# A change to a kernel

A Trainium2 kernel in raw Bass. Each change is traced through the code before it is run; then its result is given, and at the end why.

## The inputs

From the reference program:

~~~python
kernel_name = 'mk_flamingo_gated_d2_seqx_r8_9b69f9'
~~~

The reference program's inputs, by name, type and shape:

~~~text
x: float32 [32, 64, 128]
ctx_1024: float32 [32, 64, 128]
g_xattn: float32 [2]
g_ffn: float32 [2]
L0_xattn_Wq: float32 [128, 128]
L0_xattn_bq: float32 [128]
L0_xattn_Wk: float32 [128, 128]
L0_xattn_bk: float32 [128]
L0_xattn_Wv: float32 [128, 128]
L0_xattn_bv: float32 [128]
L0_xattn_Wo: float32 [128, 128]
L0_xattn_bo: float32 [128]
L0_ffn_Wr: float32 [128, 8]
L0_ffn_W1: float32 [8, 128, 512]
L0_ffn_b1: float32 [8, 512]
L0_ffn_W2: float32 [8, 512, 128]
L0_ffn_b2: float32 [8, 128]
L1_xattn_Wq: float32 [128, 128]
L1_xattn_bq: float32 [128]
L1_xattn_Wk: float32 [128, 128]
L1_xattn_bk: float32 [128]
L1_xattn_Wv: float32 [128, 128]
L1_xattn_bv: float32 [128]
L1_xattn_Wo: float32 [128, 128]
L1_xattn_bo: float32 [128]
L1_ffn_w_gate: float32 [352, 128]
L1_ffn_w_up: float32 [352, 128]
L1_ffn_w_down: float32 [128, 352]
~~~

## The kernel

This version passes the check below. Parts that the changes do not touch are left out, as marked.

~~~python
from contextlib import ExitStack
import numpy as np
import concourse.bass as bass
from concourse import mybir
F32 = mybir.dt.float32
I32 = mybir.dt.int32
ALU = mybir.AluOpType
ACT = mybir.ActivationFunctionType
AX = mybir.AxisListType.X
P = 128
B, S, D = 32, 64, 128
TILES = B * S // P
H, HD = 16, 8
E, FF, TOPK = 8, 512, 2
# ... lines 15 to 20 left out
G4 = TILES // 4
PAIRS = TILES // 2
# ... lines 23 to 27 left out
WEXP = FF + FC * D + FC
DFT = 32
SPARE = RPT
ROWS = B + SPARE
RADIX = 64
FAR = 3.0e38
RPC = 4
CODES = SLOTS // RPC
CODE_MAX = RADIX ** RPC - 1
# ... lines 37 to 44 stand in the diff
    ("iota_t", S), ("dft_g", 2 * P), ("wo1", D), ("idft_o", P), ("bo1", D),
]
COL = {}
_n = 0
for _name, _w in _COLS:
# ... lines 50 to 56 stand in the diff
    def at(self, base):
        self.base, self.n = base, 0
    def did(self, ins):
# ... lines 60 to 72 left out
def build(nc, a):
    with ExitStack() as ctx:
        def sb(name, cols, dt=F32):
# ... lines 76 to 78 left out
        xt = sb("xt", [ROWS * S])
        ctxS = sb("ctxT", [ROWS * S])
        ctxN = sb("ctxN", [TILES, D])
        par = sb("par", [NPAR])
# ... lines 83 to 85 left out
        ps = ctx.enter_context(nc.psum_tensor("ps", [P, 8, 512], F32))
# ... lines 87 to 91 left out
        def carve(start, *shape):
            return shaped(region[:, start:start + int(np.prod(shape))], shape)
# ... lines 94 to 98 left out
        def pc(name, parts=P):
            lo, hi = COL[name]
            return par[0:parts, lo:hi]
        def tile(v, t):
            return v[:, t, :] if isinstance(t, int) else v[:, bass.ds(t, 1), :].rearrange("p a d -> p (a d)")
        ctxT = shaped(ctxS[:, 0:B * S], (B, S))
        acc = shaped(ctxS[:], (ROWS, S))
        qT, kT = carve(0, B, S), carve(2048, B, S)
        kbd = [carve(4096 * (1 + i), 8, 8 * S) for i in range(2)]
        ssub = [carve(12288 + 1024 * i, H, S) for i in range(2)]
        pr = [carve(14336 + 1024 * i, H * S) for i in range(2)]
        pT = [carve(16384 + 1024 * i, 8, P) for i in range(2)]
        vbd = carve(18432, B, 8, 2 * (HD + 1))
# ... lines 112 to 117 stand in the diff
        kf, vf = carve(0, B, 2, DFT), carve(4096, B, 2, DFT)
        ctxF = carve(8192, TILES * P)
        wbuf = [carve(10240 + WEXP * i, WEXP) for i in range(4)] + [carve(25472 + WEXP * i, WEXP) for i in range(2)]
        hg = [carve(14352 + RPT * S * FC * i, FC, RPT * S) for i in range(3)]
        xg = [carve(16400 + RPT * S * i, RPT * S) for i in range(4)]
        wB = carve(17424, SLOTS)
        NW = 2 * MT * P + MLP
        NB_W = NW // BLK
        wnat, wv, wm, wd_ = (carve(19712 + NW * i, NW) for i in range(4))
# ... lines 127 to 143 left out
        tg, b64 = sm(4), sm(3, 8)
# ... lines 145 to 148 left out
        oh, mem, wt, wtT = sm(2, E), sm(E), sm(E), sm(B)
        tcol, tend, base2, rank = sm(NCOL), sm(MOE_TILES), sm(E), sm(E)
        slot_t, slot_k, ohs, ohb, ohw = sm(2, E), sm(2), sm(2, SLOTS), sm(SLOTS), sm(SLOTS)
        pk, pk1, packed, experts = sm(SLOTS), sm(CODES), sm(CODES).bitcast(I32), sm(MOE_TILES).bitcast(I32)
        v8, s4 = sm(2, 8), sm(2)
        bo1g = sm(D)
        wmx, wsc, win = sm(NB_W), sm(NB_W), sm(NB_W)
        xmx, xsc, xin = ([sm(4 * D // BLK) for _ in range(2)] for _ in range(3))
        NH = MLP // BLK
# ... lines 158 to 164 stand in the diff
        cf_done cf_used kv_done kv_used bias64_ready
        w0 w1 w2 w3 w4 w5 xg_done h_done hg_done y2_done acc_done
        wsc_ready wabs_ready wv_ready wm_ready wq_ready wq_tr wq_used bo_scaled bo_added
        x2_tr x2_done xn_c xn_c_late xf_done xf_used q_done pp_done hs_done hs_read hs_turned cf_ready corr_done corr_read
        dve_c lead_ready lead_exp lags_ready lags_turned gx_ready g_done of_done of_ready
# ... lines 170 to 176 stand in the diff
        ln = {"pool": 0}
        def ln_stats(dve, st, g0, g1):
            for t in range(g0, g1):
                st.did(dve.bn_stats(stats[:, t, :], x[:, t, :]))
            st.settle()
            for t in range(g0, g1):
                st.did(dve.bn_aggr(mv[:, t, :], stats[:, t, :]))
            st.settle()
            dve.tensor_scalar(negmean[:, g0:g1], mv[:, g0:g1, 0], -1.0, None, ALU.mult).then_inc(m["ve_ready"], 1)
            dve.tensor_scalar(ve[:, g0:g1], mv[:, g0:g1, 1], EPS, None, ALU.add).then_inc(m["ve_ready"], 1)
# ... lines 187 to 194 left out
        def powers(pool, g0, g1):
            ln["pool"] += 1
            pool.wait_ge(m["ve_ready"], 2 * ln["pool"])
            pool.tensor_tensor(rstd[:, g0:g1], ve[:, g0:g1], pc("half")[:, g0:g1], ALU.pow).then_inc(m["pow_done"], 1)
            pool.wait_ge(m["pow_done"], ln["pool"])
            pool.tensor_tensor(shift[:, g0:g1], negmean[:, g0:g1], rstd[:, g0:g1], ALU.mult).then_inc(m["rstd_ready"], 1)
# ... lines 201 to 209 left out
        def fp4_shrunk(eng, out, src, inv):
            return eng.scalar_tensor_tensor(out, src, 1.0 - 2.0 ** -24, inv, ALU.mult, ALU.mult)
        def fp4_off(eng, out, mag, z):
            return eng.scalar_tensor_tensor(out, mag, 1.5, z, ALU.max, ALU.subtract)
        def fp4_round(eng, st, v, mag, diff):
            st.step(fp4_off(eng, diff, mag, v))
            return fp4_off(eng, diff, mag, diff)
        def fp4_unscale(eng, diff, sc, nblk, out):
            return eng.tensor_tensor(blocks(out), blocks(diff), spread(sc, nblk), ALU.mult)
# ... lines 219 to 229 stand in the diff
                sp.dma_start(wall[:, e, :], a["wall"][e]).then_inc(m["ld_wall"], 16)
            sp.wait_ge(m["x1_done"], TILES)
            sp.dma_start(wnat, a["ffn"]).then_inc(m["ld_ffn"], 16)
            sp.wait_ge(m["ld_wall"], 16 * E)
            sp.wait_ge(m["experts_ready"], 1)
            def feed(j):
                e = sp.value_load(experts[0:1, j:j + 1], min_val=0, max_val=E - 1)
                if j >= 6:
                    sp.wait_ge(m["y2_done"], j - 5)
                sp.dma_start(wbuf[j % 6], wall[:, bass.ds(e, 1), :].rearrange("p a w -> p (a w)")).then_inc(w_sem[j % 6], 16)
# ... lines 240 to 242 left out
            for q in range(PAIRS):
                sp.wait_ge(m["x4_done"], q + 1)
                sp.dma_start(out[q], x[:, 2 * q:2 * q + 2, :]).then_inc(m["out_done"], 16)
# ... lines 246 to 256 stand in the diff
                pool.tensor_copy(bvrep, pc("bv_col")[:, H:H + 1].broadcast_to([P, P])).then_inc(m["bias_rows"], 1)
                pool.tensor_copy(borow, pc("ident")[:, H:H + 1].broadcast_to([P, P])).then_inc(m["bias_rows"], 1)
            def head_blocks(g):
                pool.wait_ge(m["rope_sum"], g + 1)
                pool.wait_ge(m["s_done"], 4 * (g - 1))
                cols = kT[:, 8 * g:8 * g + 8, :].rearrange("p b s -> p (b s)")
# ... lines 263 to 272 stand in the diff
                if r == 3:
                    bias_rows()
            def bias_added(g):
                pool.wait_ge(m["xn_a_late" if g >= 2 else "xn_a"], 4 * (g % 2) + 4)
# ... lines 277 to 286 stand in the diff
            powers(pool, 8, 12)
            powers(pool, 12, 15)
            powers(pool, 15, 16)
            pool.wait_ge(m["tr2_used"], G4)
            pool.wait_ge(m["packed_ready"], 1)
            def gather(first, last):
                for i in range(first, last):
                    code = pool.value_load(packed[0:1, i:i + 1], min_val=0, max_val=CODE_MAX)
                    rows = [((code // RADIX ** k) % RADIX).with_bounds(min_val=0, max_val=ROWS - 1) for k in range(RPC)]
                    for j in (2 * i, 2 * i + 1):
                        if j >= 4:
                            pool.wait_ge(m["h_done"], j - 3)
                        for k in range(RPT):
                            b = rows[RPT * (j % 2) + k]
                            pool.tensor_copy(xg[j % 4][:, S * k:S * k + S], xt[:, bass.ds(b * S, S)]).then_inc(m["xg_done"], 1)
            gather(0, 6)
            pool.wait_ge(m["wsc_ready"], 1)
            pool.tensor_tensor(blocks(wv), blocks(wnat), spread(win, NB_W), ALU.mult).then_inc(m["wv_ready"], 1)
            gather(6, 7)
            pool.wait_ge(m["wabs_ready"], 1)
            pool.tensor_tensor(blocks(wm), blocks(wm), spread(win, NB_W), ALU.mult).then_inc(m["wm_ready"], 1)
            gather(7, 8)
            pool.wait_ge(m["wm_ready"], 1)
            pool.tensor_scalar(wm, wm, FINE, 1.5, ALU.mult, ALU.max).then_inc(m["wm_ready"], 1)
# ... lines 311 to 324 left out
            def values_added(q):
                pool.wait_ge(m["of_done"], 2 * q + 2)
                pool.tensor_tensor(of1[:, 2 * q:2 * q + 2, :], of1[:, 2 * q:2 * q + 2, :], of2[:, 2 * q:2 * q + 2, :],
                                   ALU.add).then_inc(m["of_ready"], 1)
            def x_unscale(g):
                pool.wait_ge(m["xd_done"], g + 1)
                fp4_unscale(pool, qd[g % 2], xsc[g % 2], 4 * D // BLK, qv[g % 2]).then_inc(m["xq_done"], 1)
# ... lines 332 to 348 left out
        def _(act):
            def preload(function):
                act.activation(spare, pc("gate")[:, 0:1], function).then_inc(m["preloaded"], 1)
                preloads.append(function)
                act.wait_ge(m["preloaded"], len(preloads))
            preloads = []
            act.wait_ge(m["ld_par"], 16)
            act.activation(tg, pc("gate"), ACT.Tanh).then_inc(m["gates"], 1)
            def values_kept(r):
                act.wait_ge(m["v_done"], r + 1)
                for half in range(2):
# ... lines 360 to 362 left out
                    act.copy(vbd[rows, 4 * r:4 * r + 4, :, lo:lo + HD], src).then_inc(m["v_used"], 1)
            def x_transposed(g):
                act.wait_ge(m["tr1"], g + 1)
                act.copy(xt[:, 512 * g:512 * g + 512], ps[:, 6 + g % 2, :]).then_inc(m["tr1_used"], 1)
            act.wait_ge(m["vbd_zero"], 2)
            act.wait_ge(m["vbd_half"], 2)
            for r in range(4):
                values_kept(r)
# ... lines 371 to 390 stand in the diff
            def probs_turned(t):
                for half in range(2):
                    act.wait_ge(m["tp_done"], 2 * t + (half + 1))
                    act.copy(pT[t % 2][:, 4 * half:4 * half + 4, :].rearrange("p a c -> p (a c)"),
                             ps[:, 4 + half, :]).then_inc(m["pt_done"], 1)
            def output_turned(t):
                act.wait_ge(m["at_done"], t + 1)
                act.copy(anT[t % 2], ps[:, 6 + t % 2, 2 * P:3 * P]).then_inc(m["at_copied"], 1)
            def context_turned(g):
                act.wait_ge(m["cf_done"], g + 1)
                act.copy(ctxF[:, 512 * g:512 * g + 512], ps[:, CTX_BANK[g], :]).then_inc(m["cf_used"], 1)
            def tokens_turned(g):
                act.wait_ge(m["tr2"], g + 1)
                act.copy(xt[:, 512 * g:512 * g + 512], ps[:, g, :]).then_inc(m["tr2_used"], 1)
            def kv_turned(n):
# ... lines 406 to 416 stand in the diff
                    tokens_turned(0)
                if 11 <= t < 15:
                    normalise(act, 2 * (t - 11), 2 * (t - 11) + 2, m["xn_b"], 3)
            output_turned(TILES - 1)
            tokens_turned(1)
            tokens_turned(2)
            normalise(act, 12, TILES - 1, m["xn_b"], 5)
            context_turned(0)
            tokens_turned(3)
            context_turned(1)
# ... lines 427 to 436 stand in the diff
                for c in range(FC):
# ... lines 438 to 444 stand in the diff
                    act.wait_ge(m["ld_ffn"], 16)
                    act.activation(wm, wnat, ACT.Abs).then_inc(m["wabs_ready"], 1)
            preload(ACT.Exp)
            def weights_turned(g):
                act.wait_ge(m["wq_tr"], g + 1)
                dst = wdT.rearrange("p c d -> p (c d)") if g == 2 else wguT[:, MT * P * g:MT * P * (g + 1)]
                act.copy(dst, ps[:, 2 + g % 2, 0:MT * P]).then_inc(m["wq_used"], 1)
            def x_turned(g):
                act.wait_ge(m["xf_done"], g + 1)
                act.copy(xf[:, 512 * g:512 * g + 512], ps[:, 2 * (g % 2), :]).then_inc(m["xf_used"], 1)
            def sums_read(k):
# ... lines 456 to 458 left out
                act.copy(cfs.rearrange("p k c -> p (k c)"), ps[:, 4 + k, :]).then_inc(m["hs_read"], 1)
            def sums_turned(k):
# ... lines 461 to 463 left out
                act.copy(cfT.rearrange("p n c -> p (n c)"), ps[:, 6, 0:2 * P]).then_inc(m["cf_ready"], 1)
# ... lines 465 to 473 left out
            def y1_turned(g):
                act.wait_ge(m["y1_done"], g + 1)
                act.copy(y1.rearrange("p a b -> p (a b)"), ps[:, 4, :]).then_inc(m["y1_ready"], 1)
# ... lines 477 to 500 left out
            def turned_x(g):
# ... lines 502 to 504 left out
                act.copy(xqT[g % 2], ps[:, 0, :]).then_inc(m["xqt_used"], 1)
# ... lines 506 to 508 left out
            def magnitude(q):
# ... lines 510 to 512 left out
                act.activation(hm[q % 2], hh[q % 2].rearrange("p a n -> p (a n)"), ACT.Abs, scale=FINE).then_inc(m["hm_done"], 1)
            def x_magnitude(g):
# ... lines 515 to 517 left out
                act.activation(qm[g % 2], qv[g % 2], ACT.Abs, scale=FINE).then_inc(m["xm_done"], 1)
# ... lines 519 to 528 left out
            for q in range(PAIRS + 1):
# ... lines 530 to 535 left out
                if q >= 1:
                    act.wait_ge(m["ht_done"], q)
                    act.copy(hT[(q - 1) % 2].rearrange("p a k b -> p a (k b)"), ps[:, 5:7, 0:MT * P]).then_inc(m["ht_used"], 1)
# ... lines 539 to 541 left out
        def _(dve):
            st = Steps(dve, m["dve_a"])
            dve.memset(vbd[0:S, :, :, HD + 1:2 * HD + 2], 0.0).then_inc(m["vbd_zero"], 1)
            dve.memset(vbd[0:S, :, :, HD:HD + 1], 1.0).then_inc(m["vbd_zero"], 1)
            dve.wait_ge(m["ld_par"], 16)
# ... lines 547 to 557 stand in the diff
                    dve.wait_ge(m["rope_sum"], r - 1)
                for j, table in enumerate(("cos", "sin")):
# ... lines 560 to 569 stand in the diff
                    normalise(dve, TILES // 2, TILES, m["xn_a_late"], 2)
            def scores(u):
                return ps[:, 2 * u:2 * u + 2, :].rearrange("p a (h k) -> p (a h) k", k=S)
            def values_out(u):
                return ps[:, 6 + u, 0:H * (HD + 1)].rearrange("p (h d) -> p h d", d=HD + 1)
            def row_max(t):
                dve.wait_ge(m["s_done"], t + 1)
                dve.tensor_reduce(mx[t % 2], scores(t % 2), AX, ALU.max).then_inc(m["mx_done"], 1)
            def subtract(t):
                dve.wait_ge(m["mx_done"], t + 1)
# ... lines 580 to 586 stand in the diff
                dve.wait_ge(m["pv_done"], t + 1)
                dve.reciprocal(rl[t % 2], values_out(t % 2)[:, :, HD]).then_inc(m["rl_done"], 1)
            def divide(t):
                dve.wait_ge(m["rl_done"], t + 1)
                dve.tensor_tensor(an[t % 2].rearrange("p (h d) -> p h d", d=HD), values_out(t % 2)[:, :, 0:HD],
                                  rl[t % 2].unsqueeze(2).broadcast_to([P, H, HD]), ALU.mult).then_inc(m["an_done"], 1)
            def add_out(t):
                dve.wait_ge(m["y_done"], t + 1)
                dve.wait_ge(m["x_biased"], t // 4 + 1)
                dve.scalar_tensor_tensor(x[:, t, :], ps[:, 6 + t % 2, 3 * P:4 * P], tg[:, 0:1], x[:, t, :],
# ... lines 597 to 606 stand in the diff
                    row_max(t + 2)
                inverse_sums(t)
                if t + 2 < TILES:
# ... lines 610 to 620 left out
            dve.wait_ge(m["x1_done"], TILES)
            ln_stats(dve, st, TILES - 1, TILES)
            sr = Steps(dve, m["dve_r"])
            dve.tensor_scalar(b64, pc("bias1").unsqueeze(2).broadcast_to([P, 3, 8]), float(S), None, ALU.mult).then_inc(m["bias64_ready"], 1)
            def pool_group(g):
                dve.wait_ge(m["tr2_used"], g + 1)
                dve.tensor_reduce(pooled[:, 8 * g:8 * g + 8], xt[:, 512 * g:512 * g + 512].rearrange("p (b s) -> p b s", s=S),
                                  AX, ALU.add).then_inc(m["pooled_ready"], 1)
# ... lines 629 to 641 left out
            dve.tensor_tensor(mem[0:B], oh[0:B, 0, :], oh[0:B, 1, :], ALU.add).then_inc(m["route_in"], 1)
# ... lines 643 to 646 left out
            dve.tensor_scalar(tcol[0:E], tcol[0:E], 1.5 * 2 ** 23, 1.5 * 2 ** 23, ALU.add, ALU.subtract).then_inc(m["route_in"], 1)
# ... lines 648 to 651 left out
            dve.tensor_tensor(tend[0:E], ps[0:E, 2, P:P + MOE_TILES], pc("iota_j", E), ALU.is_le).then_inc(m["route_in"], 1)
# ... lines 653 to 658 left out
            dve.tensor_scalar(experts[0:1], ps[0:1, 3, 0:MOE_TILES], float(E - 1), None, ALU.min).then_inc(m["experts_ready"], 1)
# ... lines 660 to 662 left out
            dve.tensor_tensor(ohb[0:B], ohs[0:B, 0, :], ohs[0:B, 1, :], ALU.add).then_inc(m["route_in"], 1)
# ... lines 664 to 669 left out
            for k in reversed(range(RPC - 1)):
                sr.step(dve.scalar_tensor_tensor(pk1[0:1], high, float(RADIX), slot[:, :, k], ALU.mult, ALU.add))
                high = pk1[0:1]
            dve.tensor_copy(packed[0:1], pk1[0:1]).then_inc(m["packed_ready"], 1)
            sr.did(dve.tensor_scalar(wt[0:B], oh[0:B, 0, :], lw[0:B, 0:1], None, ALU.mult))
            sr.step(dve.tensor_scalar(ohw[0:B], ohs[0:B, 0, :], lw[0:B, 0:1], None, ALU.mult))
            dve.scalar_tensor_tensor(wt[0:B], oh[0:B, 1, :], lw[0:B, 1:2], wt[0:B], ALU.mult, ALU.add).then_inc(m["wt_ready"], 1)
            dve.scalar_tensor_tensor(ohw[0:B], ohs[0:B, 1, :], lw[0:B, 1:2], ohw[0:B], ALU.mult, ALU.add).then_inc(m["wt_ready"], 1)
            dve.wait_ge(m["wt_turned"], 1)
# ... lines 679 to 684 stand in the diff
            dve.wait_ge(m["packed_ready"], 1)
            def rows_of(i):
                code = dve.value_load(packed[0:1, i:i + 1], min_val=0, max_val=CODE_MAX)
                return [((code // RADIX ** k) % RADIX).with_bounds(min_val=0, max_val=ROWS - 1) for k in range(RPC)]
            def collect(j, rows):
# ... lines 690 to 692 left out
                for k, b in enumerate(rows):
                    row = acc[:, bass.ds(b, 1), :].rearrange("p a s -> p (a s)")
                    w = wB[:, RPT * j + k:RPT * j + k + 1]
                    dve.scalar_tensor_tensor(row, ps[:, 4 + j % 2, S * k:S * k + S], w, row, ALU.mult, ALU.add).then_inc(m["acc_done"], 1)
            rows = rows_of(0)
            for i in range(CODES):
# ... lines 699 to 702 left out
                if i == 1:
                    dve.wait_ge(m["ld_ffn"], 16)
# ... lines 705 to 709 left out
                if i == 3:
                    sr.settle()
                    dve.tensor_scalar(win, win, 1.0 - 2.0 ** -24, None, ALU.mult).then_inc(m["wsc_ready"], 1)
# ... lines 713 to 716 left out
            def moe_out(g):
                dve.wait_ge(m["x2_tr"], g + 1)
                dve.scalar_tensor_tensor(group(x, g), ps[:, 4 + g % 2, :], tg[:, 1:2], group(x, g),
                                         ALU.mult, ALU.add).then_inc(m["x2_done"], 1)
                dve.wait_ge(m["x2_done"], g + 1)
                ln_stats(dve, dc, 4 * g, 4 * g + 4)
            def products(g):
# ... lines 724 to 727 left out
                for z, k in ((pp, kf[:, rows]), (pq, kf[:, rows, ::-1, :])):
                    dve.tensor_tensor(z[:, rows], qps, k, ALU.mult).then_inc(m["pp_done"], 1)
            def best_lags(k):
# ... lines 731 to 736 left out
                dve.tensor_tensor(lead, corr, v8[:, :, 0:1].broadcast_to([P, 2, S]), ALU.subtract).then_inc(m["lead_ready"], 1)
# ... lines 738 to 747 left out
                dve.tensor_tensor(gw, sel, s4.unsqueeze(2).broadcast_to([P, 2, S]), ALU.mult).then_inc(m["lags_ready"], 1)
            def roll_values(q):
                dve.wait_ge(m["kv_used"], G4 + q // 2 + 1)
                dve.wait_ge(m["g_done"], q + 1)
                rows = slice(4 * q, 4 * q + 4)
                for z, (o, v) in enumerate(((of1, vf[:, rows]), (of2, vf[:, rows, ::-1, :]))):
                    gps = ps[:, q % 2, :].rearrange("p (t z u c s) -> p z t u c s", t=2, z=2, u=2, c=2)[:, z]
                    dve.tensor_tensor(o[:, 2 * q:2 * q + 2, :], gps, v, ALU.mult).then_inc(m["of_done"], 1)
            def bias_added(g):
                dve.wait_ge(m["bo_scaled"], 1)
                dve.wait_ge(*((m["xn_c_late"], 4) if g == 3 else (m["xn_c"], 4 * g + 4)))
                dve.tensor_tensor(x[:, 4 * g:4 * g + 4, :], x[:, 4 * g:4 * g + 4, :],
                                  bo1g.unsqueeze(1).broadcast_to([P, 4, D]), ALU.add).then_inc(m["bo_added"], 1)
            for g in range(G4):
                moe_out(g)
            dve.tensor_scalar(bo1g, pc("bo1"), tg[:, 2:3], None, ALU.mult).then_inc(m["bo_scaled"], 1)
# ... lines 764 to 776 left out
            def attention_out(g):
                dve.wait_ge(m["bo_added"], g + 1)
                dve.wait_ge(m["o_done"], g + 1)
                dve.scalar_tensor_tensor(group(x, g), ps[:, 5, :], tg[:, 2:3], group(x, g), ALU.mult, ALU.add).then_inc(m["x3_done"], 1)
# ... lines 781 to 793 left out
            def pair_step(q):
                u, w, n3 = q % 2, (q - 1) % 2, q % 3
                first, second = q < PAIRS, 1 <= q <= PAIRS
                if first:
                    dve.wait_ge(m["sg_done"], q + 1)
                    dve.wait_ge(m["gu_done"], q + 1)
                    dve.tensor_tensor(hh[u], sg[u], ps[:, 3:5, 0:MLP], ALU.mult).then_inc(m["hh_done"], 1)
# ... lines 801 to 817 left out
            def finish(q):
                dve.wait_ge(m["dn_done"], q + 1)
                both = x[:, 2 * q:2 * q + 2, :].rearrange("p t d -> p (t d)")
                dve.scalar_tensor_tensor(both, ps[:, 7, 0:2 * D], tg[:, 3:4], both, ALU.mult, ALU.add).then_inc(m["x4_done"], 1)
# ... lines 822 to 836 left out
                    x_scale((q + 3) // 2)
        @block.tensor
# ... lines 839 to 846 stand in the diff
                if r >= 2:
                    pe.wait_ge(m["rope_half"], 2 * (r - 1))
                w = ("wk0", "wk0r") if r < G4 else ("wq0", "wq0r")
                mm(ps[:, 2 * (r % 2), :], pc(w[0]), cols, start=True, stop=True)
                mm(ps[:, 2 * (r % 2) + 1, :], pc(w[1]), cols, start=True, stop=True).then_inc(m["proj"], 1)
            def values(r):
                if r >= 2:
                    pe.wait_ge(m["v_used"], 2 * (r - 1))
                for k in range(4):
                    for half in range(2):
                        ins = mm(ps[S * half:S * half + S, 4 + r % 2, D * k:D * k + D], ctxT[:, 4 * r + k, :], pc("wv0"),
                                 start=True, stop=True)
                ins.then_inc(m["v_done"], 1)
            def turn(g, src, bank, done):
# ... lines 861 to 872 stand in the diff
            values(5)
            for h in range(2):
                for g in (2 * h, 2 * h + 1):
                    pe.wait_ge(m["xn_a_late" if h else "xn_a"], 4 * (g % 2) + 4)
# ... lines 877 to 888 stand in the diff
            def keys_queries(t):
                g = t // 4
                if g == 0:
                    pe.wait_ge(m["kbd_first"], 8)
                elif g == 1:
                    pe.wait_ge(m["kbd_second"], 8)
                else:
                    pe.wait_ge(m["kbd_done"], 8 * (g - 1))
                pe.wait_ge(m["rope_sum"], G4 + g + 1)
# ... lines 898 to 904 stand in the diff
                    rows = slice(S * half, S * half + S)
                    ins = mm(ps[S * row:S * row + S, 2 * (t % 2) + half, :], qT[rows, 2 * t + row, :],
                             kbd[g % 2][rows, :, k:k + S], start=True, stop=True)
                ins.then_inc(m["s_done"], 1)
            def turn_probs(t):
                pe.wait_ge(m["exp_done"], t + 1)
                for half in range(2):
# ... lines 912 to 918 stand in the diff
                    ins.then_inc(m["tp_done"], 1)
            def weigh_values(t):
                pe.wait_ge(m["pt_done"], 2 * t + 2)
# ... lines 922 to 928 stand in the diff
                        ins = mm(ps[S * row:S * row + S, 6 + t % 2, n * c:n * c + n], pT[t % 2][:, c, S * row:S * row + S],
                                 vbd[:, 2 * t + row, c, :], start=True, stop=True)
                ins.then_inc(m["pv_done"], 1)
            def turn_output(t):
                pe.wait_ge(m["an_done"], t + 1)
                tr(ps[:, 6 + t % 2, 2 * P:3 * P], an[t % 2], ident).then_inc(m["at_done"], 1)
            def project_out(t):
                pe.wait_ge(m["at_copied"], t + 1)
                mm(ps[:, 6 + t % 2, 3 * P:4 * P], anT[t % 2], pc("wo_t"), start=True, stop=True).then_inc(m["y_done"], 1)
# ... lines 938 to 944 left out
            def pool_tokens(first, last):
                for t in range(first, last):
                    normalised(t)
                    ins = mm(ps[:, 5, 2 * (t - 8):2 * (t - 8) + 2], xn[:, t, :], pc("dft")[:, 0:P:S], start=True, stop=True)
                return ins
            def turn_tokens(g):
                for k in range(4):
                    normalised(4 * g + k)
# ... lines 953 to 965 stand in the diff
                    keys_queries(t + 2)
                if t >= 1:
                    turn_output(t - 1)
                if t == TILES - 1:
# ... lines 970 to 976 left out
            def context_tiles(first, last):
                pe.wait_ge(m["ld_ctxn"], 16)
                for n in range(first, last):
                    g = n // 4
                    if n == 4 or n == 8:
                        pe.wait_ge(m["x1_done"], TILES - 2 + g)
# ... lines 983 to 991 left out
            def context_kv(n, first=0, last=4):
                bank = 6 + n % 2 if n < G4 else 2 + n % 2
                if first == 0:
                    pe.wait_ge(m["cf_used"], (2, 3, 3, G4)[n] if n < G4 else G4)
                    if 2 <= n < G4 or n >= G4 + 2:
                        pe.wait_ge(m["kv_used"], n - 1)
                    elif n == G4:
                        pe.wait_ge(m["xf_used"], G4)
                    elif n == G4 + 1:
                        pe.wait_ge(m["pp_done"], 2 * G4)
                lo = 512 * (n % G4)
                mm(ps[:, bank, P * first:P * last], pc("wk1" if n < G4 else "wv1"), ctxF[:, lo + P * first:lo + P * last], start=True, stop=False)
                ins = frequency_bias(bank, 1 + n // G4, slice(2 * first, 2 * last))
                if last == 4:
                    ins.then_inc(m["kv_done"], 1)
# ... lines 1007 to 1009 left out
            pool_tokens(12, TILES).then_inc(m["pool_sums"], 1)
# ... lines 1011 to 1013 left out
            mm(ps[0:B, 1, 0:E], pooled, pc("wr"), start=True, stop=True).then_inc(m["route_mm"], 1)
# ... lines 1015 to 1019 left out
            mm(ps[0:B, 2, 0:E], pc("before_b", B), mem[0:B], start=True, stop=True).then_inc(m["route_mm"], 1)
            context_tiles(10, 11)
            pe.wait_ge(m["route_in"], 2)
            mm(ps[0:E, 2, P:P + MOE_TILES], pc("upto_e", E), tcol[0:E, 0:MOE_TILES], start=True, stop=True)
            mm(ps[0:B, 0, 0:E], tcol[0:E, 0:B], pc("before_e", E), start=True, stop=True).then_inc(m["route_mm"], 1)
            context_tiles(11, 12)
            pe.wait_ge(m["route_in"], 3)
            pe.wait_ge(m["tr2_used"], G4)
            mm(ps[0:1, 3, 0:MOE_TILES], pc("ones", E)[:, 0:1], tend[0:E], start=True, stop=True).then_inc(m["route_mm"], 1)
            context_tiles(12, 15)
# ... lines 1030 to 1052 stand in the diff
            def second(j):
                w = wbuf[j % 6]
                pe.wait_ge(m["hg_done"], j + 1)
                if j >= 2:
                    pe.wait_ge(m["acc_done"], RPT * (j - 1))
                elif j == 0:
                    pe.wait_ge(m["cf_used"], G4)
# ... lines 1060 to 1100 left out
            def sum_heads(h):
                pe.wait_ge(m["pp_done"], 4 * h + 4)
                if h == 0:
                    pe.wait_ge(m["x2_done"], G4)
# ... lines 1105 to 1111 left out
            def turn_sums(h):
                pe.wait_ge(m["hs_read"], h + 1)
                pe.wait_ge(*((m["cf_ready"], h) if h else (m["kv_used"], G4)))
# ... lines 1115 to 1119 left out
            def correlate(h):
                pe.wait_ge(m["cf_ready"], h + 1)
                pe.wait_ge(*((m["corr_read"], h) if h else (m["kv_used"], G4)))
# ... lines 1123 to 1149 left out
            def turn_lags(h):
                pe.wait_ge(m["lags_ready"], h + 1)
                pe.wait_ge(*((m["cf_ready"], 2) if h else (m["hs_read"], 1)))
                tr(ps[:, 4 + 2 * h, 0:P], gw.rearrange("p b s -> p (b s)"), ident).then_inc(m["lags_turned"], 1)
# ... lines 1154 to 1169 left out
            def out_tokens(g):
# ... lines 1171 to 1173 left out
                mm(ps[:, 5, :], pc("idft_o"), y1.rearrange("p a b -> p (a b)"), start=True, stop=True).then_inc(m["o_done"], 1)
# ... lines 1175 to 1205 left out
            def gate_up(q):
# ... lines 1207 to 1209 left out
                for n in range(2):
                    if n:
                        pe.wait_ge(*((m["hh_done"], q) if q else (m["y1_ready"], G4)))
# ... lines 1213 to 1217 left out
            def turn_h(q):
# ... lines 1219 to 1221 left out
                else:
                    pe.wait_ge(m["x3_done"], G4)
# ... lines 1224 to 1253 left out
def _constants():
# ... lines 1255 to 1282 left out
    cos, sin = np.cos(th), np.sin(th)
# ... lines 1284 to 1295 left out
    two = np.eye(2)
# ... lines 1297 to 1303 left out
def kernel(**inputs):
# ... lines 1305 to 1308 left out
    cols = _constants()
    for n, k in (("wq0", "Wq"), ("wk0", "Wk"), ("wv0", "Wv")):
        cols[n] = z["L0_xattn_" + k].T
# ... lines 1312 to 1317 left out
    cols["gate"] = np.tile(np.stack([z["g_xattn"], z["g_ffn"]], axis=1).reshape(1, 4), (P, 1))
# ... lines 1319 to 1329 left out
    cols["bo1"] = np.tile(z["L1_xattn_bo"], (P, 1))
    par = np.zeros((P, NPAR), np.float32)
# ... lines 1332 to 1353 left out
~~~

## The check

Each version is built for the chip and then run in the instruction-level simulator with its race detector on. The run must end, and the outputs must be finite and agree with the reference within bounds. A version can fail by a data race, a semaphore race, a deadlock, NaN or inf, wrong values, a read of memory that it has not written, or a refusal by the build. The simulator fills memory that was never written with NaN and refuses most reads of bytes that still belong to an earlier tile. The race detector takes semaphore waits and drains, with what follows from them, as order. Queue order serves between TensorE's matmuls and transposes, except in the row-tile case below; on another engine it does not order a compute instruction's write after an earlier compute instruction's read, whatever the distance. It also counts as data races, when nothing orders them, two engines on one PSUM bank and 32-partition quadrant, reads included; two matmuls from different row tiles of one tiling mode into one bank and quadrant; and two Pool instructions in which different Q7 cores both read or both write the same 16 partitions, the cores being counted from each operand's start partition. A wait on an engine's compute instruction covers its earlier compute instructions. Most reads of SBUF or PSUM bytes last written under another tensor's name are refused, padding included.

## Change 1, to the kernel above

~~~diff
--- before.py
+++ after.py
@@ -37,8 +37,8 @@
 CTX_BANK = (4, 6, 7, 4)
 TOP4 = 4
 _COLS = [
-    ("ident", P), ("wk0", D), ("wk0r", D), ("wq0", D), ("wq0r", D), ("cos", S), ("sin", S), ("wv0", D),
-    ("bias0", 4), ("gate", 4), ("half", TILES),
+    ("wk0", D), ("wk0r", D), ("cos", S), ("sin", S), ("bias0", 4), ("wv0", D), ("ident", P),
+    ("gate", 4), ("half", TILES), ("wq0", D), ("wq0r", D),
     ("wo0", 2 * D), ("bv_col", 32), ("wo_t", D), ("wr", E), ("iota_e", E), ("iota_s", SLOTS), ("spare", SLOTS), ("iota_j", MOE_TILES), ("before_b", B), ("ones", P),
     ("bcol", 1), ("before_e", E), ("upto_e", E), ("b2", D),
     ("dft", P), ("wq1", D), ("wk1", D), ("wv1", D), ("bias1", 3), ("heads", 15 * H), ("idft_p", P), ("idft_r", P),
@@ -50,7 +50,7 @@
     COL[_name] = (_n, _n + _w)
     _n += _w
 NPAR = _n
-NPAR_A = COL["wo0"][0]
+NPAR_K, NPAR_A = COL["cos"][0], COL["wo0"][0]
 class Steps:
     def __init__(self, eng, sem):
         self.eng, self.sem, self.base, self.n = eng, sem, 0, 0
@@ -112,6 +112,7 @@
         an = [carve(23040 + P * i, P) for i in range(2)]
         anT = [carve(23296 + P * i, P) for i in range(2)]
         rl = [carve(23552 + H * i, H) for i in range(2)]
+        qraw = [[carve(24064 + 1024 * i + 512 * j, 8, S) for j in range(2)] for i in range(2)]
         bout, bvrep, borow = carve(23584, D), carve(23712, P), carve(23840, P)
         hsum, hmask = carve(23968, H), carve(23984, 8)
         rt = [[carve(12288 + 1024 * i + 512 * j, 8, S) for j in range(2)] for i in range(2)]
@@ -158,7 +159,7 @@
         hsc, hin = ([sm(2 * NH) for _ in range(3)] for _ in range(2))
         hmx = [sm(2 * NH, 2)[:, :, 0] for _ in range(3)]
         assert taken[0] <= 2136, taken[0]
-        names = """ld_par ld_x0 ld_x1 ld_ctx0 ld_ctx1 ld_rest ld_ctxn ld_wall ld_ffn kbd_first kbd_second kbd_done spare_zero vbd_zero vbd_half hmask_ready bias_rows bias_product bias_ready x_biased gates preloaded
+        names = """ld_wk ld_par ld_x0 ld_x1 ld_ctx0 ld_ctx1 ld_ctx2 q_raw q_turned ld_rest ld_ctxn ld_wall ld_ffn kbd_first kbd_second kbd_done spare_zero vbd_zero vbd_half hmask_ready bias_rows bias_product bias_ready x_biased gates preloaded
         ve_ready pow_done rstd_ready xn_a xn_a_late dve_a proj rope_half rope_sum v_done v_used tr1 tr1_used
         s_done mx_done s_sub exp_done tp_done pt_done pv_done rl_done an_done at_done at_copied y_done x1_done
         xn_b xn_b_late tr2 tr2_used pool_sums pooled_ready route_mm route_in dve_r ld_ready le_ready experts_ready packed_ready weights_spread wt_ready wt_turned wt_copied b2_done acc_ready
@@ -170,7 +171,7 @@
         y1_done y1_ready o_done x3_done
         xn_d xv_done xm_done xd_done xq_done xqt_done xqt_used gate_done gu_done sg_done hh_done hv_done hm_done hd_done hq_done ht_done ht_used dn_done x4_done out_done dve_d""".split()
         m = {n: ctx.enter_context(nc.semaphore(n)) for n in names}
-        x_sem, ctx_sem = [m["ld_x0"], m["ld_x1"]], [m["ld_ctx0"], m["ld_ctx1"]]
+        x_sem = [m["ld_x0"], m["ld_x1"]]
         w_sem = [m[f"w{i}"] for i in range(6)]
         block = ctx.enter_context(nc.Block())
         scale = float(HD) ** -0.5
@@ -219,11 +220,13 @@
         @block.sync
         def _(sp):
             xs = a["x"].rearrange("(t u) s d -> (u s) t d", u=2)
-            sp.dma_start(par[:, 0:NPAR_A], a["par"][:, 0:NPAR_A]).then_inc(m["ld_par"], 16)
-            for h in range(2):
-                cols, ts = slice(B * S // 2 * h, B * S // 2 * (h + 1)), slice(TILES // 2 * h, TILES // 2 * (h + 1))
-                sp.dma_start(ctxS[:, cols], a["ctxT"][:, cols]).then_inc(ctx_sem[h], 16)
-                sp.dma_start(x[:, ts, :], xs[:, ts, :]).then_inc(x_sem[h], 16)
+            sp.dma_start(par[:, 0:NPAR_K], a["par"][:, 0:NPAR_K]).then_inc(m["ld_wk"], 16)
+            sp.dma_start(ctxS[:, 0:8 * S], a["ctxT"][:, 0:8 * S]).then_inc(m["ld_ctx0"], 16)
+            sp.dma_start(par[:, NPAR_K:NPAR_A], a["par"][:, NPAR_K:NPAR_A]).then_inc(m["ld_par"], 16)
+            sp.dma_start(ctxS[:, 8 * S:16 * S], a["ctxT"][:, 8 * S:16 * S]).then_inc(m["ld_ctx1"], 16)
+            sp.dma_start(x[:, 0:TILES // 2, :], xs[:, 0:TILES // 2, :]).then_inc(m["ld_x0"], 16)
+            sp.dma_start(ctxS[:, 16 * S:B * S], a["ctxT"][:, 16 * S:B * S]).then_inc(m["ld_ctx2"], 16)
+            sp.dma_start(x[:, TILES // 2:TILES, :], xs[:, TILES // 2:TILES, :]).then_inc(m["ld_x1"], 16)
             sp.dma_start(par[:, NPAR_A:NPAR], a["par"][:, NPAR_A:NPAR]).then_inc(m["ld_rest"], 16)
             sp.dma_start(ctxN[:], a["ctx"].rearrange("(t u) s d -> (u s) t d", u=2)).then_inc(m["ld_ctxn"], 16)
             for e in range(E):
@@ -246,11 +249,12 @@
             sp.wait_ge(m["out_done"], 16 * PAIRS)
         @block.gpsimd
         def _(pool):
+            pool.memset(xt[:, B * S:ROWS * S], 0.0).then_inc(m["spare_zero"], 1)
+            pool.wait_ge(m["spare_zero"], 1)
             pool.memset(vbd[S:P, :, :, 0:HD + 1], 0.0).then_inc(m["vbd_half"], 1)
             pool.wait_ge(m["vbd_half"], 1)
             pool.memset(vbd[S:P, :, :, 2 * HD + 1:2 * HD + 2], 1.0).then_inc(m["vbd_half"], 1)
             pool.wait_ge(m["vbd_half"], 2)
-            pool.memset(xt[:, B * S:ROWS * S], 0.0).then_inc(m["spare_zero"], 1)
             pool.memset(acc[:, B:ROWS, :], 0.0).then_inc(m["spare_zero"], 1)
             def bias_rows():
                 pool.wait_ge(m["ld_rest"], 16)
@@ -263,10 +267,9 @@
                 for j in range(8):
                     pool.tensor_scalar(kbd[g % 2][:, j, :], cols, hmask[:, j:j + 1], None, ALU.mult).then_inc(m["kbd_done"], 1)
             pool.wait_ge(m["hmask_ready"], 2)
-            for r in range(2 * G4):
-                if r == 2:
-                    powers(pool, 0, 8)
-                    powers(pool, 8, 16)
+            for r in range(G4 + 2):
+                if r in (1, 2):
+                    powers(pool, 8 * (r - 1), 8 * r)
                 pool.wait_ge(m["rope_half"], 2 * (r + 1))
                 dst = (kT if r < G4 else qT)[:, 8 * (r % G4):8 * (r % G4) + 8, :]
                 pool.tensor_tensor(dst, rt[r % 2][0], rt[r % 2][1], ALU.add).then_inc(m["rope_sum"], 1)
@@ -277,10 +280,19 @@
                 pool.wait_ge(m["bias_ready"], 1)
                 pool.tensor_tensor(x[:, 4 * g:4 * g + 4, :], x[:, 4 * g:4 * g + 4, :],
                                    bout.unsqueeze(1).broadcast_to([P, 4, D]), ALU.add).then_inc(m["x_biased"], 1)
+            def late_queries(g):
+                for j, table in enumerate(("cos", "sin")):
+                    pool.wait_ge(m["q_raw"], 2 * (g - 2) + j + 1)
+                    pool.tensor_tensor(qraw[g - 2][j], qraw[g - 2][j], pc(table).unsqueeze(1).broadcast_to([P, 8, S]),
+                                       ALU.mult).then_inc(m["q_turned"], 1)
+                pool.wait_ge(m["q_turned"], 2 * (g - 1))
+                pool.tensor_tensor(qT[:, 8 * g:8 * g + 8, :], qraw[g - 2][0], qraw[g - 2][1], ALU.add).then_inc(m["rope_sum"], 1)
+            late_queries(2)
             bias_added(0)
             bias_added(1)
             head_blocks(2)
             bias_added(2)
+            late_queries(3)
             bias_added(3)
             head_blocks(3)
             powers(pool, 0, 8)
@@ -371,20 +383,26 @@
             normalise(act, 0, TILES // 2, m["xn_a"], 1)
             x_transposed(0)
             x_transposed(1)
-            def second_blocks(first):
+            def key_blocks(g, first, last):
                 act.wait_ge(m["hmask_ready"], 2)
-                act.wait_ge(m["rope_sum"], 2)
-                cols = kT[:, 8:16, :].rearrange("p b s -> p (b s)")
-                for j in range(first, first + 4):
-                    act.activation(kbd[1][:, j, :], cols, ACT.Identity, scale=hmask[:, j:j + 1]).then_inc(m["kbd_second"], 1)
+                act.wait_ge(m["rope_sum"], g + 1)
+                cols = kT[:, 8 * g:8 * g + 8, :].rearrange("p b s -> p (b s)")
+                for j in range(first, last):
+                    act.activation(kbd[g][:, j, :], cols, ACT.Identity, scale=hmask[:, j:j + 1]).then_inc(m["kbd_second" if g else "kbd_first"], 1)
+            def late_projection(g):
+                act.wait_ge(m["proj"], G4 + g + 1)
+                col = COL["bias0"][0]
+                for j in range(2):
+                    act.activation(qraw[g - 2][j].rearrange("p b s -> p (b s)"), ps[:, 2 * g + j, :], ACT.Identity,
+                                   bias=par[:, col + j:col + j + 1]).then_inc(m["q_raw"], 1)
             values_kept(4)
             values_kept(5)
-            second_blocks(0)
+            key_blocks(0, 4, 8)
             values_kept(6)
             values_kept(7)
             x_transposed(2)
             x_transposed(3)
-            second_blocks(4)
+            key_blocks(1, 0, 4)
             def exponent(t):
                 act.wait_ge(m["s_sub"], t + 1)
                 act.activation(pr[t % 2], ssub[t % 2].rearrange("p h s -> p (h s)"), ACT.Exp, scale=scale).then_inc(m["exp_done"], 1)
@@ -406,11 +424,16 @@
                 act.wait_ge(m["kv_done"], n + 1)
                 z, bank = (kf, 6 + n % 2) if n < G4 else (vf, 2 + n % 2)
                 act.copy(z[:, 8 * (n % G4):8 * (n % G4) + 8].rearrange("p b c s -> p (b c s)"), ps[:, bank, :]).then_inc(m["kv_used"], 1)
+            late_projection(2)
             exponent(0)
+            late_projection(3)
+            key_blocks(1, 4, 6)
             for t in range(TILES):
                 probs_turned(t)
                 if t + 1 < TILES:
                     exponent(t + 1)
+                if t == 0:
+                    key_blocks(1, 6, 8)
                 if t >= 1:
                     output_turned(t - 1)
                 if t == TILES - 1:
@@ -427,10 +450,9 @@
             act.wait_ge(m["ld_ready"], 1)
             act.activation(le[0:B], ld[0:B], ACT.Exp).then_inc(m["le_ready"], 1)
             context_turned(2)
+            preload(ACT.Gelu)
             context_turned(3)
             kv_turned(0)
-            act.wait_ge(m["b2_done"], 1)
-            act.copy(acc[:, 0:B, :], ps[:, 2, 0:B].unsqueeze(2).broadcast_to([P, B, S])).then_inc(m["acc_ready"], 1)
             kv_turned(1)
             def gelu(j):
                 act.wait_ge(m["h_done"], j + 1)
@@ -438,7 +460,6 @@
                     ins = act.activation(hg[j % 3][:, c, :], ps[:, j % 3, RPT * S * c:RPT * S * (c + 1)], ACT.Gelu,
                                          bias=wbuf[j % 6][:, FF + FC * D + c:FF + FC * D + c + 1])
                 ins.then_inc(m["hg_done"], 1)
-            preload(ACT.Gelu)
             for j in range(MOE_TILES):
                 gelu(j)
                 if j == 6:
@@ -547,11 +568,10 @@
             dve.tensor_reduce(hsum, pc("ident").rearrange("p (h d) -> p h d", d=HD), AX, ALU.add).then_inc(m["hmask_ready"], 1)
             dve.wait_ge(m["hmask_ready"], 1)
             dve.tensor_tensor(hmask, hsum[:, 0:8], hsum[:, 8:H], ALU.add).then_inc(m["hmask_ready"], 1)
-            for r in range(2 * G4):
-                if r == 2:
-                    for h in range(2):
-                        dve.wait_ge(x_sem[h], 16)
-                        ln_stats(dve, st, 8 * h, 8 * h + 8)
+            for r in range(G4 + 2):
+                if r in (1, 2):
+                    dve.wait_ge(x_sem[r - 1], 16)
+                    ln_stats(dve, st, 8 * (r - 1), 8 * r)
                 col = COL["bias0"][0] + (2 if r < G4 else 0)
                 dve.wait_ge(m["proj"], r + 1)
                 if r >= 2:
@@ -560,10 +580,10 @@
                     dve.scalar_tensor_tensor(
                         rt[r % 2][j], ps[:, 2 * (r % 2) + j, :].rearrange("p (b s) -> p b s", s=S), par[:, col + j:col + j + 1],
                         pc(table).unsqueeze(1).broadcast_to([P, 8, S]), ALU.add, ALU.mult).then_inc(m["rope_half"], 1)
-                if r in (2, 5):
+                if r == 2:
                     dve.wait_ge(m["rope_sum"], 1)
                     dve.wait_ge(m["hmask_ready"], 2)
-                    for j in range(0 if r == 2 else 4, 4 if r == 2 else 8):
+                    for j in range(4):
                         dve.tensor_scalar(kbd[0][:, j, :], kT[:, 0:8, :].rearrange("p b s -> p (b s)"), hmask[:, j:j + 1], None,
                                           ALU.mult).then_inc(m["kbd_first"], 1)
                 if r == 3:
@@ -580,7 +600,7 @@
                 if t >= 2:
                     dve.wait_ge(m["exp_done"], t - 1)
                 else:
-                    dve.wait_ge(m["rope_sum"], 2 * G4 - 1 + t)
+                    dve.wait_ge(m["rope_sum"], G4 + 1 + t)
                 dve.tensor_tensor(ssub[t % 2], scores(t % 2), mx[t % 2].unsqueeze(2).broadcast_to([P, H, S]),
                                   ALU.subtract).then_inc(m["s_sub"], 1)
             def inverse_sums(t):
@@ -597,10 +617,10 @@
                                          ALU.mult, ALU.add).then_inc(m["x1_done"], 1)
             row_max(0)
             subtract(0)
+            row_max(1)
             dve.wait_ge(m["gates"], 1)
             dve.wait_ge(m["bias_product"], 1)
-            dve.tensor_scalar(bout, ps[:, 4, 0:D], tg[:, 0:1], None, ALU.mult).then_inc(m["bias_ready"], 1)
-            row_max(1)
+            dve.tensor_scalar(bout, ps[:, 7, 0:D], tg[:, 0:1], None, ALU.mult).then_inc(m["bias_ready"], 1)
             subtract(1)
             for t in range(TILES):
                 if t + 2 < TILES:
@@ -679,6 +699,8 @@
             dve.tensor_copy(wtT[0:E], ps[0:E, 3, P:P + B]).then_inc(m["wt_copied"], 1)
             dve.wait_ge(m["wt_turned"], 2)
             dve.tensor_copy(wB, ps[:, 1, 0:SLOTS]).then_inc(m["weights_spread"], 1)
+            dve.wait_ge(m["b2_done"], 1)
+            dve.tensor_copy(acc[:, 0:B, :], ps[:, 3, 2 * P:2 * P + B].unsqueeze(2).broadcast_to([P, B, S])).then_inc(m["acc_ready"], 1)
             dve.wait_ge(m["weights_spread"], 1)
             dve.wait_ge(m["spare_zero"], 2)
             dve.wait_ge(m["acc_ready"], 1)
@@ -839,8 +861,6 @@
         def _(pe):
             mm, tr = pe.matmul, pe.transpose
             ident = pc("ident")
-            pe.wait_ge(m["ld_par"], 16)
-            pe.wait_ge(m["ld_ctx0"], 16)
             def project(r):
                 src = ctxT if r < G4 else shaped(xt[:, 0:B * S], (B, S))
                 cols = src[:, 8 * (r % G4):8 * (r % G4) + 8, :].rearrange("p b s -> p (b s)")
@@ -861,12 +881,21 @@
                 for k in range(4):
                     ins = tr(ps[:, bank, P * k:P * k + P], src[:, 4 * g + k, :], ident)
                 ins.then_inc(done, 1)
-            for r in range(2):
-                project(r)
-                values(r)
+            pe.wait_ge(m["spare_zero"], 1)
+            zero = xt[:, B * S:ROWS * S]
+            for _ in range(8):
+                mm(ps[:, 7, 0:P], zero, zero, start=True, stop=True)
+            pe.wait_ge(m["ld_wk"], 16)
+            pe.wait_ge(m["ld_ctx0"], 16)
+            project(0)
+            pe.wait_ge(m["ld_par"], 16)
+            values(0)
+            values(1)
+            pe.wait_ge(m["ld_ctx1"], 16)
+            project(1)
             values(2)
             values(3)
-            pe.wait_ge(m["ld_ctx1"], 16)
+            pe.wait_ge(m["ld_ctx2"], 16)
             project(2)
             project(3)
             values(4)
@@ -877,12 +906,18 @@
                     if g >= 2:
                         pe.wait_ge(m["tr1_used"], g - 1)
                     turn(g, xn, 6 + g % 2, m["tr1"])
-                for g in (2 * h, 2 * h + 1):
-                    pe.wait_ge(m["tr1_used"], g + 1)
-                    project(G4 + g)
                 if h == 0:
+                    for g in range(2):
+                        pe.wait_ge(m["tr1_used"], g + 1)
+                        project(G4 + g)
                     values(6)
                     values(7)
+            def late_project(g):
+                pe.wait_ge(m["tr1_used"], g + 1 if g == 2 else G4)
+                pe.wait_ge(m["v_used"], 4 * G4)
+                cols = xt[:, 512 * g:512 * g + 512]
+                mm(ps[:, 2 * g, :], pc("wq0"), cols, start=True, stop=True)
+                mm(ps[:, 2 * g + 1, :], pc("wq0r"), cols, start=True, stop=True).then_inc(m["proj"], 1)
             def keep_clock(n, bank):
                 for _ in range(n):
                     mm(ps[:, bank, 3 * P:4 * P], ident, pc("dft"), start=True, stop=True)
@@ -898,7 +933,7 @@
                 if t >= 2:
                     pe.wait_ge(m["s_sub"], t - 1)
                 else:
-                    pe.wait_ge(m["rope_half"], 4 * G4 - 2 + 2 * t)
+                    pe.wait_ge(m["rope_half"], 2 * G4 + 2 + 2 * t)
                 for n in range(4):
                     half, row = n % 2, (n % 2 + n // 2) % 2
                     k = S * (2 * (t % 4) + row)
@@ -912,7 +947,7 @@
                     if t >= 1:
                         pe.wait_ge(m["pt_done"], 2 * t - 1 + half)
                     elif half == 0:
-                        pe.wait_ge(m["bias_ready"], 1)
+                        pe.wait_ge(m["q_raw"], 2)
                     for k in range(4):
                         c = P * (4 * half + k)
                         ins = tr(ps[:, 4 + half, P * k:P * k + P], pr[t % 2][:, c:c + P], ident)
@@ -922,7 +957,7 @@
                 if t >= 2:
                     pe.wait_ge(m["x1_done"], t - 1)
                 else:
-                    pe.wait_ge(m["tr1_used"], G4)
+                    pe.wait_ge(*((m["bias_ready"], 1) if t else (m["q_raw"], 4)))
                 n = 2 * (HD + 1)
                 for c in range(8):
                     for row in range(2):
@@ -953,13 +988,14 @@
                 pe.wait_ge(m["s_sub"], TILES - 1 + g // 2)
                 turn(g, xn, g, m["tr2"])
             keys_queries(0)
+            late_project(2)
+            late_project(3)
+            keys_queries(1)
             pe.wait_ge(m["ld_rest"], 16)
-            pe.wait_ge(m["v_used"], 4 * G4)
             pe.wait_ge(m["bias_rows"], 2)
-            mm(ps[:, 4, 0:D], bvrep, pc("wo_t"), start=True, stop=False)
-            mm(ps[:, 4, 0:D], borow, pc("wo0")[:, 0:D], start=False, stop=True).then_inc(m["bias_product"], 1)
-            keys_queries(1)
-            keep_clock(6, 5)
+            pe.wait_ge(m["q_raw"], 4)
+            mm(ps[:, 7, 0:D], bvrep, pc("wo_t"), start=True, stop=False)
+            mm(ps[:, 7, 0:D], borow, pc("wo0")[:, 0:D], start=False, stop=True).then_inc(m["bias_product"], 1)
             for t in range(TILES):
                 turn_probs(t)
                 if t + 2 < TILES:
@@ -1030,23 +1066,23 @@
             pe.wait_ge(m["route_in"], 4)
             mm(ps[0:1, 0, 0:SLOTS], pc("bcol", B), ohb[0:B], start=True, stop=True).then_inc(m["route_mm"], 1)
             context_tiles(15, 16)
-            context_kv(0, 0, 2)
+            context_kv(0)
+            context_kv(1, 0, 2)
             pe.wait_ge(m["wt_ready"], 1)
             tr(ps[0:E, 3, P:P + B], wt[0:B], pc("ident", B)[:, 0:B]).then_inc(m["wt_turned"], 1)
             pe.wait_ge(m["wt_ready"], 2)
             mm(ps[:, 1, 0:SLOTS], pc("ones", B), ohw[0:B], start=True, stop=True).then_inc(m["wt_turned"], 1)
-            context_kv(0, 2, 4)
+            context_kv(1, 2, 4)
             pe.wait_ge(m["wt_copied"], 1)
-            mm(ps[:, 2, 0:B], pc("b2", E), wtT[0:E], start=True, stop=True).then_inc(m["b2_done"], 1)
-            context_kv(1)
+            mm(ps[:, 3, 2 * P:2 * P + B], pc("b2", E), wtT[0:E], start=True, stop=True).then_inc(m["b2_done"], 1)
             def hidden(j):
                 w = wbuf[j % 6]
                 pe.wait_ge(w_sem[j % 6], 16 * (j // 6 + 1))
                 pe.wait_ge(m["xg_done"], RPT * (j + 1))
                 if j >= 3:
                     pe.wait_ge(m["hg_done"], j - 2)
-                elif j >= 1:
-                    pe.wait_ge(*((m["weights_spread"], 1) if j == 1 else (m["acc_ready"], 1)))
+                elif j == 1:
+                    pe.wait_ge(m["weights_spread"], 1)
                 for c in range(FC):
                     ins = mm(ps[:, j % 3, RPT * S * c:RPT * S * (c + 1)], w[:, P * c:P * c + P], xg[j % 4], start=True, stop=True)
                 ins.then_inc(m["h_done"], 1)
~~~

### Trace

1. The hunks in order.
   - `_COLS` is reordered. `NPAR_K` is new, and `NPAR_A` stays the start of "wo0".
   - `qraw` is carved at 24064..26112.
   - New semaphores are `ld_wk`, `ld_ctx2`, `q_raw` and `q_turned`.
   - The loads are cut into seven DMAs.
   - The Pool memset of the spare `xt` columns moves first.
   - The rope loops run 6 trips instead of 8. `late_queries` (Pool), `late_projection` (ACT) and `late_project` (PE; banks 4,5 and 6,7) replace trips 6 and 7.
   - `kbd` building is split between DVE and ACT.
   - The bias product moves from bank 4 to bank 7.
   - `preload(ACT.Gelu)` moves earlier.
   - The `acc` seed goes from ACT to DVE, and b2 from bank 2 to bank 3.
   - PE gets eight warm-up matmuls, reordered projections and new wait values.

2. Loads. `ld_wk` covers wk0 and wk0r, all that `project(0)` takes from `par`. PE waits `ld_par` before `values(0)`, which needs wv0. wq0 and wq0r precede "wo0", so `ld_par` covers them. `ld_ctx0` brings batches 0..7: `project(0)` and `values(0)`, `values(1)` use exactly those. `project(1)`, `values(2)`, `values(3)` use 8..15, after `ld_ctx1`. `project(2)` onward follows `ld_ctx2`. Does Pool read cos and sin unordered? It waits `hmask_ready` 2, which DVE raises after `ld_par`.

3. Warm-up. `zero` is 2·64 = 128 columns of `xt`, memset by Pool with the first `spare_zero` increment. Pool waits for that value before going on, and the acc memset makes the second, so PE's wait of 1 has one meaning. The next writer of bank 7 is `turn(1, ...)`, on the same PE queue.

4. Rope loop. DVE trip 1 does `ln_stats` 0..8, then Pool trip 1 does `powers(0, 8)` on `ve_ready` 2; trip 2 repeats with 4. DVE trip r waits `rope_sum` r-1 and Pool raises it in trip r-2, so neither waits on the other's future. PE `project(5)` waits `rope_half` 8, which comes from trip 3. `turn(2)` needs `xn_a_late` from DVE trip 3, which needs Pool's trip-2 powers. All advance.

5. Is there a cycle among `values` and ACT? `values(5)` waits `v_used` 8, given by `values_kept(0..3)`. `project(4)` and `project(5)` need `tr1_used` 1 and 2, from `x_transposed(0)` and `(1)`, which ACT does before `values_kept(4)`. `values(6)` waits 10, after `values_kept(4)`. ACT's `key_blocks(0, 4, 8)` needs only `rope_sum` 1. The queue orders agree.

6. `kbd`. `kbd_first`: four from DVE at trip 2, four from ACT; the wait is 8, the total. `kbd_second`: 4 + 2 + 2 from ACT; the wait of 8 comes at t=4, while the last two come in ACT's t=0. PE issues `keys_queries(4)` in its t=2 trip, so the order holds.

7. Late projection banks. `late_project(2)` writes 4 and 5 after `v_used` 16, that is eight `values_kept` with two increments each. `late_project(3)` writes 6 and 7 after `tr1_used` 4. `proj` then reads 7 and 8, what ACT waits as `G4 + g + 1`. The q biases are `bias0` columns 0 and 1, as in `(2 if r < G4 else 0)`. (ps + bias) times the table, then the sum, gives the same value.

8. Reuse of those banks. `turn_probs(0)` waits `q_raw` 2, both reads of banks 4 and 5. The bias product in bank 7 waits `q_raw` 4. `weigh_values(0)` uses bank 6 after `q_raw` 4; `weigh_values(1)` uses bank 7 after `bias_ready`, DVE's read of it. The `v_used` wait removed near the bias product reappears in `late_project`, so `vbd` stays ordered for `weigh_values`.

9. Score banks. Trip 4 uses banks 0,1 and trip 5 banks 2,3. `keys_queries(0)` waits `rope_half` 2·4+2 = 10, and t=1 waits 12, the last value that exists. `ssub` shares bytes with `rt` at 12288; `subtract(0)` and `subtract(1)` wait `rope_sum` 5 and 6, Pool's last reads of `rt[0]` and `rt[1]`.

10. Does the start of attention deadlock? ACT: `late_projection(2)`, `exponent(0)` (needs `s_sub` 1), `late_projection(3)`. DVE: `row_max(0)`, `subtract(0)`, `row_max(1)`, then `bias_product`. PE: keys 0, late 2, late 3, keys 1, then `q_raw` 4. `s_sub` 1 needs only keys 0 and `rope_sum` 5. `exponent(0)` therefore runs, `q_raw` reaches 4, and the bias product follows. Pool's `late_queries(2)` needs `q_raw` 2; `bias_added(0)` needs `bias_ready`. `late_queries(3)` sits behind `head_blocks(2)`, which needs `s_done` 4, and is required as `rope_sum` 8 only at t=12. No cycle.

11. `qraw` bytes. `hmask` ends at 23992. 25472..26112 overlaps `wbuf[4]`, whose feed waits `experts_ready`, long after `rope_sum` 8 has passed through PE and DVE. The region already reaches 25472 + 2·1028 = 27528 if FC is 4. Carves in omitted lines cannot be checked. Pool's in-place products follow `q_raw`; its sum waits `q_turned` 2, then 4.

12. `acc` and b2. PE writes bank 3 columns 256..288 after `wt_copied`, so DVE's reads of bank 3 (`experts`, then `wtT`) are over. DVE reads it after `b2_done`. PE reaches b2 through `context_kv(1, ...)`, needing `cf_used` 3, which ACT gives before the Gelu preload and `context_turned(3)`; and `wt_ready`, `wt_copied`, which DVE gives before waiting on `b2_done`. No cycle. The old ctxT readers are PE matmuls, earlier than b2.

13. Removed waits. `hidden(2)` lost `acc_ready`; bank 2 no longer holds b2, and its former DVE reads precede `weights_spread`, waited at j=1. `context_kv(1, 0, 2)` uses bank 7 after `cf_used` 3, ACT's read of that bank. Its halves are finished groups in turn, so clearing the bank's bits, which the Trainium skill's PSUM page puts on a first matmul, loses nothing. ACT's `gelu` is ordered by `h_done`. Is DVE's bank 3 read ordered before the next write there? `second(2)` waits `acc_done` 2, after the seed; bank 3 writers before that are not printed.

14. ACT functions. Identity and copy sit in every table set, by the Trainium skill's ScalarE page, so moving the Gelu preload before `context_turned(3)` is harmless.

15. Weighing. No fault appears in printed lines. The riskiest new access is the bias product in bank 7 beside the late projection, closed by `pe.wait_ge(m["q_raw"], 4)` and by `bias_ready` at t=1. Residual risk lies in the unseen carves and bank 3 users. The forecast is a pass.

Verdict before the run: it passes the check (chance of passing: 80 in 100).

### Result

The version passed the check. It also gave the right result on a Trainium2 chip.

## Why change 1 passed

A near version failed with a data race:

~~~text
RaceCondition: Serialization hazard (Pool instruction with Q7 core 4 writing SBUF partitions 64-79 then Pool instruction with Q7 core 0 writing SBUF partitions 64-79): the earlier instruction is Pool instruction #5 and engine Pool is only synchronized with Pool instructions through #4 when the current instruction issues; two Q7 cores both reading, or both writing, the same 16 SBUF partitions at the same time can corrupt data and hang the Pool engine (seen on trn2 hardware). Make the Pool engine wait for the earlier instruction's completion before it issues the current one.
Earlier instruction:
[cut]
~~~

From that version to this one:

~~~diff
--- before.py
+++ after.py
@@ -251,4 +251,5 @@
         def _(pool):
             pool.memset(xt[:, B * S:ROWS * S], 0.0).then_inc(m["spare_zero"], 1)
+            pool.wait_ge(m["spare_zero"], 1)
             pool.memset(vbd[S:P, :, :, 0:HD + 1], 0.0).then_inc(m["vbd_half"], 1)
             pool.wait_ge(m["vbd_half"], 1)
~~~

The weak point is the order of the Pool memsets. The change moves `pool.memset(xt[:, B * S:ROWS * S], 0.0)` ahead of `pool.memset(vbd[S:P, :, :, 0:HD + 1], 0.0)`. The first starts at partition 0, so core 4 writes partitions 64-79. The second starts at S = 64, so core 0 writes those same partitions. Different bytes do not help: the hazard is two Q7 cores writing one group of 16 partitions.

The near version lacked only `pool.wait_ge(m["spare_zero"], 1)`. Its message names core 4, then core 0, on partitions 64-79, with Pool synchronized only through the instruction before the earlier one. The message's text is cut, but these two memsets are the pair: the only line that differs stands between them, and `pool.wait_ge(m["vbd_half"], 1)` already holds what follows the second. The wait makes Pool hold the `vbd` memset until the `xt` memset has completed.

The deciding rule is in the message and the check. The Trainium skill's GPSIMD page supports it: consecutive Pool instructions are no barrier between cores. The hazard is real on trn2; no chip run of the near version is shown.

In the earlier kernel the `xt` memset came after both `vbd` memsets, behind `pool.wait_ge(m["vbd_half"], 2)`. That wait still guards the later `acc` memset, which starts at partition 0 again.

The trace in hindsight. The forecast was right. Step 3 met the deciding line, "Pool waits for that value before going on", but used it only for the meaning of PE's wait; the core overlap was never raised, and step 15 named the bank 7 bias product as the riskiest access instead. Step 5 is false in "needs only `rope_sum` 1": `key_blocks` also has `act.wait_ge(m["hmask_ready"], 2)`; no cycle follows, since DVE raises it before its rope loop. Step 11 left carves in omitted lines open, and step 13 left bank 3 writers open; the clean run reports no fault at either, though those lines stay unprinted.

To carry over. When a full-partition Pool instruction is moved next to one whose operand starts at another partition, count the Q7 cores from each start and, where different cores both read or both write the same 16 partitions, check that a Pool wait on the first one's completion or an explicit Pool drain stands between them.
